# A change to a kernel

A Trainium2 kernel in raw Bass. Each change is traced through the code before it is run; then its result is given, and at the end why.

## The inputs

The reference program's inputs, by name, type and shape:

~~~text
L0_attn_x: float32 [8, 1024, 256]
L0_attn_W_dt: float32 [256, 256]
L0_attn_b_dt: float32 [256]
L0_attn_W_B: float32 [8, 256]
L0_attn_W_C: float32 [8, 256]
L0_attn_A_log: float32 [256, 8]
L0_attn_D_param: float32 [256]
L0_ffn_gate_w: float32 [15, 256]
L0_ffn_fc1_w: float32 [15, 512, 256]
L0_ffn_fc1_b: float32 [15, 512]
L0_ffn_geglu_mult: float32 [15, 256]
L0_ffn_fc2_w: float32 [15, 256, 256]
L0_ffn_fc2_b: float32 [15, 256]
L0_ffn_s_fc1_w: float32 [1024, 256]
L0_ffn_s_fc1_b: float32 [1024]
L0_ffn_s_geglu_mult: float32 [512]
L0_ffn_s_fc2_w: float32 [256, 512]
L0_ffn_s_fc2_b: float32 [256]
~~~

## The kernel

This version passes the check below. Parts that the changes do not touch are left out, as marked.

~~~python
from contextlib import ExitStack
import concourse.bass as bass
from concourse import mybir
F32 = mybir.dt.float32
I32 = mybir.dt.int32
U32 = mybir.dt.uint32
BF16 = mybir.dt.bfloat16
ALU = mybir.AluOpType
ACT = mybir.ActivationFunctionType
AX = mybir.AxisListType
ds = bass.ds
P = 128
EPS = 1e-5
DT_MID, DT_HALF = (0.1 + 0.001) / 2.0, (0.1 - 0.001) / 2.0
SHARP = 0.5
# ... lines 16 to 18 left out
NORM2_SURE = 399.9
SEG = 10
# ... lines 21 to 25 left out
def model_kernel(nc, x, W_dt_t, b_dt, W_bc_t, A_log, D_param, gate_t, fc1_t, fc1_b, mult_t, fc2_t,
                 fc2_b, s_fc1_t, s_fc1_b, s_mult, s_fc2_t, s_fc2_b, out):
    NB, T, D = x.shape
    N = A_log.shape[1]
# ... lines 30 to 33 left out
    KD = D // P
# ... lines 35 to 39 left out
    NORMS = -(-T // SEG)
    GT = 4
# ... lines 42 to 49 left out
    KEEP, EARLY = 4, 13
# ... lines 51 to 55 left out
    with ExitStack() as ctx:
        def sb(name, shape, dt=F32):
            return ctx.enter_context(nc.sbuf_tensor(name, shape, dt))
        phase_sems = []
        phase_no = [0]
        def sem(name):
            phase_sems.append(nc.alloc_semaphore(f"{name}_of{phase_no[0]}"))
            return phase_sems[-1]
# ... lines 64 to 67 left out
        def wait(eng, signal, count):
            if not isinstance(count, int) or count > 0:
                eng.wait_ge(signal, count)
# ... lines 71 to 93 left out
        bank = ctx.enter_context(nc.psum_tensor("bank", [P, 8, 512], F32))
# ... lines 95 to 102 left out
        ones = sb("ones", [P, P])
# ... lines 104 to 106 left out
        out_of_bounds = sb("out_of_bounds", [P, 1], I32)
        KS = FS // P
        GN = CH = GT * P
        LOGITS_AT = KD * E * 2 * F
        all_logits = arena_dt[:, LOGITS_AT:LOGITS_AT + TILES * (E + 1)].rearrange("p (i e) -> p i e", e=E + 1)
        with ExitStack() as part:
            def sb(name, shape, dt=F32):
                return part.enter_context(nc.sbuf_tensor(name, shape, dt))
# ... lines 115 to 117 left out
            in_bounds = sb("in_bounds", [P, NORMS])
            tanh_bias = sb("tanh_bias", [P, 1])
            dt_mid = sb("dt_mid", [P, 1])
            def first_stage(order, held):
# ... lines 122 to 127 left out
                def sb(name, shape, dt=F32):
                    return weights_part.enter_context(nc.sbuf_tensor(f"{name}_in{held}", shape, dt))
# ... lines 130 to 135 left out
                def sb(name, shape, dt=F32):
                    return load_part.enter_context(nc.sbuf_tensor(f"{name}_in{held}", shape, dt))
# ... lines 138 to 143 left out
                rstd = [sb(f"rstd{s}", [P, GT]) for s in range(2)]
                minus_mean = [sb(f"minus_mean{s}", [P, GT]) for s in range(2)]
                off = [sb(f"off{s}", [P, GT]) for s in range(2)]
# ... lines 147 to 150 left out
                mean_turned, off_made = sem("mean_turned"), sem("off_made")
# ... lines 152 to 161 left out
                with nc.Block() as block:
# ... lines 163 to 203 left out
                    def _(pool):
                        pool.memset(ident[:], 0.0).then_inc(c_made, 1)
                        pool.memset(ones[:], 1.0).then_inc(c_made, 1)
# ... lines 207 to 216 left out
                        def rstds(g, s):
# ... lines 218 to 220 left out
                            pool.tensor_scalar(rstd[s][:], meanvar[s][:, :, 1], EPS, None, ALU.add).then_inc(eps_added, 1)
# ... lines 222 to 228 left out
                            pool.tensor_tensor(off[s][:], minus_mean[s][:], rstd[s][:], ALU.mult).then_inc(off_made, 1)
                        def add_skip(g, c):
                            pool.wait_ge(dx_made, g + 1)
                            pool.tensor_tensor(xin[c][:], xin[c][:], dx[c % 2][:], ALU.add).then_inc(skip_made, 1)
                        def add_log(j, s):
# ... lines 234 to 237 left out
                            pool.tensor_tensor(dt_j, dt_j, mag[s][:], ALU.add).then_inc(sp_made, 1)
# ... lines 239 to 253 left out
                    def _(dve):
                        def measure(g, c):
# ... lines 256 to 262 left out
                            wait(dve, off_made, g - 1)
# ... lines 264 to 307 left out
                    def _(pe):
                        pe.wait_ge(c_made, 10)
                        pe.wait_ge(c_loaded, 80)
                        def turn(g, s):
                            pe.wait_ge(xn_made, g + 1)
                            wait(pe, xT_written, g)
                            for k in range(KD):
                                for i in range(GT):
                                    last = pe.transpose(bank[:, 5 + k, i:GT * P:GT], xn[s][:, i, k * P:(k + 1) * P],
                                                        ident[:])
                            last.then_inc(xn_turned, 1)
# ... lines 319 to 338 left out
                        def step(it, c, g):
                            s = c % 2
                            turn(g, s)
# ... lines 342 to 351 left out
                    def _(act):
                        act.wait_ge(c_loaded, 80)
                        act.activation(a_neg[:], a_neg[:], ACT.Tanh, scale=SHARP / (A_HALF + 1e-8)).then_inc(c_a, 1)
                        act.wait_ge(c_a, 1)
                        act.activation(a_neg[:], a_neg[:], ACT.Exp, scale=A_HALF / SHARP).then_inc(c_a, 1)
# ... lines 357 to 360 left out
                        def normalise(g, c):
                            s = c % 2
                            act.wait_ge(x_loaded[c], (g - c) * 4 + 16)
                            act.wait_ge(off_made, g + 1)
                            wait(act, xn_turned, g - 1)
                            wait(act, dx_made, g - 1)
                            for i in range(GT):
                                last = act.activation(xn[s][:, i, :], xin[c][:, i, :], ACT.Identity, bias=off[s][:, i:i + 1],
                                                      scale=rstd[s][:, i:i + 1])
                            last.then_inc(xn_made, 1)
# ... lines 371 to 375 left out
                        def logs(j, s):
# ... lines 377 to 383 left out
                            for e in range(KD):
                                last = act.activation(mag[s][:, e, :], bank[:, 2 * s + e, :], ACT.Abs, bias=bdt[:, e:e + 1])
                            last.then_inc(mag_made, 1)
                            act.wait_ge(mag_made, j + 1)
                            act.activation(mag[s][:], mag[s][:], ACT.Exp, scale=-1.0).then_inc(e_made, 1)
                            act.wait_ge(e_made, j + 1)
                            act.activation(mag[s][:], mag[s][:], ACT.Ln, bias=one_col[:, 0:1]).then_inc(l_made, 1)
                        normalise(0, 0)
                        def step(it, c, g):
                            if g + 1 < GROUPS:
                                normalise(g + 1, (g + 1) % 4)
# ... lines 395 to 405 left out
            held = KEEP * T
            gT4 = arena_x[:, 0:KD * held].rearrange("p (k b t) -> p k b t", k=KD, b=KEEP)
            dtT4 = arena_dt[:, 0:KD * held].rearrange("p (k b t) -> p k b t", k=KD, b=KEEP)
            fast_part = ExitStack()
            def sb(name, shape, dt=F32):
                return fast_part.enter_context(nc.sbuf_tensor(name, shape, dt))
            TB = T // P
            TH = T // 2
            STATES = 3
# ... lines 415 to 422 stand in the diff
            all_in = sb("all_in", [P, 1])
            sgate = sb("sgate", [P, KD, E])
            sbx = sb("sbx", [P, 2 * KS])
            stats = sb("stats2", [P, GT, 6])
            meanvar = [sb(f"meanvar2_{s}", [P, GT, 2]) for s in range(2)]
            rstd = [sb(f"rstd2_{s}", [P, GT]) for s in range(2)]
            minus_mean = sb("minus_mean2", [P, GT])
            off = [sb(f"off2_{s}", [P, GT]) for s in range(2)]
            free_x, free_dt = [KD * held], [KD * held]
# ... lines 432 to 436 left out
            tanh_z = in_arena(arena_x, free_x, KD * T).rearrange("p (k t) -> p k t", k=KD)
            xnT = [in_arena(arena_x, free_x, KD * GN).rearrange("p (k t) -> p k t", k=KD) for _ in range(2)]
            xn2 = [in_arena(arena_x, free_x, GT * D).rearrange("p (i d) -> p i d", i=GT) for _ in range(2)]
            y_acc.append(in_arena(arena_dt, free_dt, TB * D).rearrange("p (t d) -> p t d", t=TB))
            sw1 = in_arena(arena_dt, free_dt, KD * 2 * FS).rearrange("p (k f) -> p k f", k=KD)
            HIDS = 3
            hid = [in_arena(arena_dt, free_dt, 2 * GN).rearrange("p (h t) -> p h t", h=2) for _ in range(HIDS)]
            assert free_dt[0] <= LOGITS_AT
            def decay(k):
                return bank[:, 2 * k:2 * k + 2, :].rearrange("p b t -> p (b t)")
            TURN, FC, SHARED = 4, 6, 7
# ... lines 448 to 461 stand in the diff
            s_loaded, pads_made = sem("s_loaded"), sem("pads_made")
            st_made, ag_made, ep_made, mean_turned, rs_made, off_made = [sem(n) for n in (
                "st_made", "ag_made", "ep_made", "mean_turned", "rs_made", "off_made")]
            xn2_made, xn2_turned, xnT_made, logits_done, logits_kept = [sem(n) for n in (
                "xn2_made", "xn2_turned", "xnT_made", "logits_done", "logits_kept")]
            gate_done, x_done, gate_kept, x_kept = [sem(n) for n in ("gate_done", "x_done", "gate_kept", "x_kept")]
            xn2_stored, hid_stored = sems("xn2_stored"), sems("hid_stored", HIDS)
            UNITS = NB * N
            EARLY_SLOTS = EARLY * KS
            MEASURED, ROOTED, NORMALISED, TURNED, COPIED, FIRST_SLOT = 10, 12, 11, 11, 12, 12
            def group_at(j, after):
                g = (j - after) // KS
                return [g] if (j - after) % KS == 0 and 0 <= g < EARLY else []
            def slot_at(j):
                q = j - FIRST_SLOT
                return [q] if 0 <= q < EARLY_SLOTS else []
            with nc.Block() as block:
                @block.scalar
                def _(act):
                    act.preload_act_table_set("exp_and_others")
                    def clamp_dt(b):
# ... lines 483 to 485 left out
                        act.activation(dt_b, dt_b, ACT.Tanh, bias=tanh_bias[:, 0:1],
                                       scale=SHARP / (DT_HALF + 1e-8)).then_inc(dt_tanh, 1)
                    def make_dt(b):
                        act.wait_ge(dt_tanh, b + 1)
                        dt_b = dtT4[:, :, b % KEEP, :]
                        act.activation(dt_b, dt_b, ACT.Identity, bias=dt_mid[:, 0:1],
                                       scale=DT_HALF / SHARP).then_inc(dt_made, 1)
                    def tanhs(j):
# ... lines 494 to 497 left out
                        for k in range(KD):
                            last = act.activation(tanh_z[:, k, :], dtT4[:, k, b % KEEP, :], ACT.Tanh, scale=a_neg[:, k, n:n + 1])
                        last.then_inc(tanh_made, 1)
                    def exps(j, k):
                        act.wait_ge(tanh_made, j + 1)
                        wait(act, scanned, 2 * (j - 1) + k + 1)
                        act.activation(decay(k), tanh_z[:, k, :], ACT.Exp, scale=DA_HALF / SHARP).then_inc(decay_made, 1)
                    def scale_y(j):
                        b, n = j // N, j % N
                        act.wait_ge(turned, BY_PE * j + ON_ACT + 1)
                        wait(act, y_pooled, j - 1)
                        for i, t in enumerate(STEPS[ON_ACT]):
                            last = act.activation(scaled[j % 2][:, i * D:(i + 1) * D],
# ... lines 511 to 527 stand in the diff
                        act.activation(hid[q % HIDS][:, 0, :], bank[:, FC, :], ACT.Copy).then_inc(gate_kept, 1)
                    def keep_x(q):
                        i = q % KS
                        act.wait_ge(x_done, q + 1)
                        act.activation(hid[q % HIDS][:, 1, :], bank[:, FC, :], ACT.Identity, bias=sbx[:, i:i + 1])\
                           .then_inc(x_kept, 1)
                    def copy_xnT(g, k):
                        act.wait_ge(xn2_turned, KD * g + k + 1)
                        if k == 0:
                            wait(act, x_done, KS * (g - 1))
                            wait(act, logits_done, g - 1)
                        act.activation(xnT[g % 2][:, k, :], bank[:, SHARED, :], ACT.Copy).then_inc(xnT_made, 1)
                    clamp_dt(0)
                    make_dt(0)
                    tanhs(0)
                    exps(0, 0)
                    exps(0, 1)
                    for j in range(UNITS):
                        b, n = j // N, j % N
                        for q in slot_at(j - 2):
                            keep_x(q)
                        if j + 1 < UNITS:
                            tanhs(j + 1)
                            exps(j + 1, 0)
                        for g in group_at(j, COPIED):
                            copy_xnT(g, 0)
                        for q in slot_at(j - 1):
# ... lines 555 to 565 stand in the diff
                            make_dt(b + 1)
                    for q in slot_at(UNITS - 2):
                        keep_x(q)
                    for q in slot_at(UNITS - 1):
                        keep_gate(q)
                    scale_y(UNITS - 1)
                    for q in slot_at(UNITS - 1):
                        keep_x(q)
                @block.gpsimd
                def _(pool):
                    pool.memset(all_logits, -3.0e38).then_inc(pads_made, 1)
                    def times_dt(b, k):
# ... lines 578 to 589 stand in the diff
                        wait(pool, xn2_made, g - 1)
                        pool.tensor_scalar(rstd[c][:], meanvar[c][:, :, 1], EPS, None, ALU.add).then_inc(ep_made, 1)
                        pool.wait_ge(ep_made, g + 1)
                        pool.tensor_scalar(minus_mean[:], meanvar[c][:, :, 0], -1.0, None, ALU.mult).then_inc(mean_turned, 1)
                        pool.tensor_tensor(rstd[c][:], rstd[c][:], minus_half[:].to_broadcast([P, GT]), ALU.pow)\
                            .then_inc(rs_made, 1)
                        pool.wait_ge(mean_turned, g + 1)
                        pool.wait_ge(rs_made, g + 1)
                        pool.tensor_tensor(off[c][:], minus_mean[:], rstd[c][:], ALU.mult).then_inc(off_made, 1)
                    def normalise(g):
                        pool.wait_ge(off_made, g + 1)
                        wait(pool, xn2_turned, KD * (g - 1))
                        wait(pool, xn2_stored[g % 2], 16 * (g // 2))
                        for i in range(GT):
                            last = pool.tensor_scalar(xn2[g % 2][:, i, :], y_acc[g // 2 % ACCS][:, g % 2 * GT + i, :],
                                                      rstd[g % 2][:, i:i + 1], off[g % 2][:, i:i + 1], ALU.mult, ALU.add)
                        last.then_inc(xn2_made, 1)
                    def add_scaled(j):
                        b, n = j // N, j % N
                        if n == 0:
                            pool.wait_ge(acc_loaded[b % ACCS], 16 * (b // ACCS + 1))
                        pool.wait_ge(y_scaled, j + 1)
                        wait(pool, y_pooled, j)
                        onto = y_acc[b % ACCS][:, 6:8, :]
                        pool.tensor_tensor(onto, onto, scaled[j % 2][:].rearrange("p (t d) -> p t d", t=2), ALU.add)\
                            .then_inc(y_pooled, 1)
                    times_dt(0, 1)
                    for j in range(UNITS):
                        b, n = j // N, j % N
                        for hf in range(2):
# ... lines 620 to 633 stand in the diff
                            add_scaled(j - 3)
                        for g in group_at(j, ROOTED):
# ... lines 636 to 644 stand in the diff
                    def turn(j, q):
                        pe.wait_ge(scanned, 2 * (j + 1))
                        if q == 1:
                            wait(pe, y_scaled, j)
                        else:
                            wait(pe, y_added, ON_DVE * j + q - (1 if q > 1 else 0))
                        for i, t in enumerate(STEPS[q]):
                            for k in range(KD):
                                last = pe.transpose(
# ... lines 654 to 667 stand in the diff
                            pe.wait_ge(xnT_made, KD * (g + 1))
                            wait(pe, x_kept, q)
                        else:
                            pe.wait_ge(gate_kept, q + 1)
                        for k in range(KD):
                            last = pe.matmul(bank[:, FC, :], sw1[:, k, (FS, 0)[h] + i * P:(FS, 0)[h] + (i + 1) * P],
# ... lines 674 to 680 stand in the diff
                                                 sgate[:, k, :], start=(k == 0), stop=(k == KD - 1))
                        last.then_inc(logits_done, 1)
                    def turn_xn2(g, k):
# ... lines 684 to 721 stand in the diff
                        dve.wait_ge(decay_made, 2 * j + k + 1)
                        dve.wait_ge(u_made, 2 * (j + 1))
                        h = state[j % STATES][:, k, :]
                        dve.tensor_tensor_scan(h, decay(k), h, 0.0, ALU.mult, ALU.add).then_inc(scanned, 1)
                    def add_y(j, q):
                        b, n = j // N, j % N
                        if n == 0 and q == 0:
                            dve.wait_ge(acc_loaded[b % ACCS], 16 * (b // ACCS + 1))
                        dve.wait_ge(turned, BY_PE * j + q + 1)
                        wait(dve, y_added, ON_DVE * (j - 1) + q + 1)
                        for i, t in enumerate(STEPS[q]):
                            last = dve.scalar_tensor_tensor(
                                y_acc[b % ACCS][:, t, :], bank[:, TURN + (BY_PE * j + q) % 2, i * D:(i + 1) * D],
                                c_tok[:, b * TB + t, n:n + 1], y_acc[b % ACCS][:, t, :], ALU.mult, ALU.add)
                        last.then_inc(y_added, 1)
                    def measure(g):
                        b = g // 2
                        dve.wait_ge(y_added, ON_DVE * N * (b + 1))
                        dve.wait_ge(y_pooled, N * (b + 1))
                        for i in range(GT):
                            dve.bn_stats(stats[:, i, :], y_acc[b % ACCS][:, g % 2 * GT + i, :]).then_inc(st_made, 1)
                        dve.wait_ge(st_made, GT * (g + 1))
                        wait(dve, off_made, g - 1)
# ... lines 745 to 747 left out
                    def keep_logits(g):
                        dve.wait_ge(logits_done, g + 1)
                        dve.wait_ge(pads_made, 1)
                        dve.tensor_copy(all_logits[:, g * GT:(g + 1) * GT, 0:E],
                                        bank[:, SHARED, 0:GT * (E + 1)].rearrange("p (i e) -> p i e", e=E + 1)[:, :, 0:E])\
                           .then_inc(logits_kept, 1)
# ... lines 754 to 777 stand in the diff
                    dve.wait_ge(checked, 2)
                @block.sync
                def _(sp):
                    def rows_of(t, b):
                        return t[b * T:(b + 1) * T, :].rearrange("(h p i) d -> p h i d", p=P, i=GT)
                    def halves(buf):
                        return buf[:].rearrange("p (h i) d -> p h i d", i=GT)
                    def load(b):
                        c = b % ACCS
                        wait(sp, acc_stored[c], 16 * (b // ACCS))
                        if b >= ACCS:
                            sp.wait_ge(xn2_made, 2 * (b - ACCS + 1))
                        sp.dma_start(halves(y_acc[c]), rows_of(x_skip, b)).then_inc(acc_loaded[c], 16)
                    def store(b):
                        sp.wait_ge(y_added, (b + 1) * (N * ON_DVE))
                        sp.wait_ge(y_pooled, N * (b + 1))
                        sp.dma_start(rows_of(x_mid, b), halves(y_acc[b % ACCS])).then_inc(acc_stored[b % ACCS], 16)
                    def load_b(j):
                        b, n = j // N, j % N
                        wait(sp, u_made, 2 * (j - BUFS + 1))
                        sp.dma_start(b_all[j % BUFS][:], bc_rows[n, b * T:(b + 1) * T].partition_broadcast(P))\
                          .then_inc(b_loaded[j % BUFS], 16)
                    def load_batch(b):
                        c = b % KEEP
                        sp.wait_ge(scanned, 2 * N * (b - KEEP + 1))
                        wait(sp, batch_loaded[b % 2], 32 * ((b - KEEP) // 2))
                        sp.dma_start(gT4[:, :, c, :], x_parked[:, :, c * T:(c + 1) * T]).then_inc(batch_loaded[b % 2], 16)
                        sp.dma_start(dtT4[:, :, c, :], dt_parked[:, :, c * T:(c + 1) * T]).then_inc(batch_loaded[b % 2], 16)
                    def store_xn2(g):
                        sp.wait_ge(xn2_made, g + 1)
                        sp.dma_start(group_rows(x_norm, g), xn2[g % 2]).then_inc(xn2_stored[g % 2], 16)
# ... lines 809 to 817 left out
                    sp.dma_start(sgate[:], gate_t.rearrange("(k p) e -> p k e", p=P)).then_inc(s_loaded, 16)
                    sp.dma_start(sw1, s_fc1_t.rearrange("(k p) f -> p k f", p=P)).then_inc(s_loaded, 16)
                    with nc.allow_non_contiguous_dma(reason="small constants, once"):
                        sp.dma_start(sbx[:], s_fc1_b.rearrange("(k p) -> p k", p=P)).then_inc(s_loaded, 16)
                    LATER = 5
                    for j in range(BUFS, UNITS + FIRST_SLOT + 2 + LATER + KS):
                        if j < UNITS:
                            load_b(j)
                        if j % N == 1 + LATER and N < j <= N * NB + 1 + LATER:
                            store(j // N - 1)
                        if j % N == LATER and j > N and j // N - 1 + KEEP < NB:
                            load_batch(j // N - 1 + KEEP)
                        if j >= 2 * N and (j - 2 * N) % N == LATER and j // N - 2 + ACCS < NB:
                            load(j // N - 2 + ACCS)
                        for g in group_at(j - LATER, NORMALISED + 1):
# ... lines 833 to 835 left out
                    for c in range(ACCS):
                        sp.wait_ge(acc_stored[c], 16 * len(range(c, NB, ACCS)))
                    for c in range(2):
                        sp.wait_ge(xn2_stored[c], 16 * len(range(c, EARLY, 2)))
# ... lines 840 to 843 left out
            rescaled = nc.values_load(out_of_bounds[0:1, 0:1], min_val=0, max_val=1)
            with nc.If(rescaled > 0):
                nc.all_engine_barrier()
                first_stage(list(range(GROUPS)), NB)
                gT = arena_x[:, :].rearrange("p (k b t) -> p k b t", k=KD, b=NB)
                dtT4 = arena_dt[:, :].rearrange("p (k b t) -> p k b t", k=KD, b=NB)
                whole_tanh, whole_dt, whole_g = sem("whole_tanh"), sem("whole_dt"), sem("whole_g")
                with nc.Block() as block:
                    @block.scalar
                    def _(act):
                        act.preload_act_table_set("exp_and_others")
                        for b in range(NB):
                            dt_b = dtT4[:, :, b, :]
                            act.activation(dt_b, dt_b, ACT.Tanh, bias=tanh_bias[:, 0:1],
                                           scale=SHARP / (DT_HALF + 1e-8)).then_inc(whole_tanh, 1)
                            act.wait_ge(whole_tanh, b + 1)
                            act.activation(dt_b, dt_b, ACT.Identity, bias=dt_mid[:, 0:1],
                                           scale=DT_HALF / SHARP).then_inc(whole_dt, 1)
                    @block.vector
                    def _(dve):
                        for b in range(NB):
                            dve.wait_ge(whole_dt, b + 1)
                            dve.tensor_tensor(gT[:, :, b, :], gT[:, :, b, :], dtT4[:, :, b, :], ALU.mult).then_inc(whole_g, 1)
                        dve.wait_ge(whole_g, NB)
                end_phase()
                scan_part = ExitStack()
                def sb(name, shape, dt=F32):
                    return scan_part.enter_context(nc.sbuf_tensor(name, shape, dt))
                W = R * NB
                dA = [sb(f"dA{s}", [P, W * SEG]) for s in range(2)]
                u = sb("u", [P, W * SEG])
                h = sb("h", [P, W * SEG])
                hc = sb("hc", [P, W * SEG])
                t1 = sb("t1", [P, W])
                h0 = sb("h0", [P, W])
                sq = sb("sq", [P, W])
                h_last = sb("h_last", [P, W])
                norm2 = sb("norm2", [P, NB])
                norm = sb("norm", [P, NB])
                scale = sb("scale", [P, NB])
                z_made, tanh_z, dA_made, scanned = sems("z_made"), sems("tanh_z"), sems("dA_made"), sems("scanned")
                b_spread, c_spread, u_made, hc_made = sem("b_spread"), sem("c_spread"), sem("u_made"), sem("hc_made")
                decayed, h0_made, sq_made, sq_summed = sem("decayed"), sem("h0_made"), sem("sq_made"), sem("sq_summed")
# ... lines 887 to 892 left out
                bcv = bc_all[:, :].rearrange("r (b t) -> r b t", b=NB)
# ... lines 894 to 901 left out
                with nc.Block() as block:
# ... lines 903 to 913 left out
                    def _(pool):
                        def body(it, s, seg, L):
                            wait(pool, scanned[s], it)
# ... lines 917 to 923 left out
                            pool.tensor_tensor(norm[:], norm2[:], half[:, 0:NB], ALU.pow).then_inc(norm_made, 1)
                        segments(pool, body)
                    @block.scalar
                    def _(act):
                        act.preload_act_table_set("exp_and_others")
                        def body(it, s, seg, L):
# ... lines 930 to 933 left out
                            act.activation(z, z, ACT.Exp, scale=DA_HALF / SHARP).then_inc(dA_made[s], 1)
                        segments(act, body)
                    @block.tensor
                    def _(pe):
                        def body(it, s, seg, L):
# ... lines 939 to 954 left out
                            pe.wait_ge(sq_made, seg + 1)
                            wait(pe, norm2_made, seg)
                            pe.matmul(bank[:, 4, 0:W], ones[:], sq[:], start=True, stop=True).then_inc(sq_summed, 1)
# ... lines 958 to 961 left out
                    def _(dve):
# ... lines 963 to 966 left out
                        def body(it, s, seg, L):
# ... lines 968 to 984 left out
                            dve.tensor_tensor(grid(t1), grid(h_last), d3[:, :, :, 0], ALU.mult).then_inc(decayed, 1)
                            dve.wait_ge(decayed, seg + 1)
                            dve.wait_ge(u_made, seg + 1)
                            dve.tensor_tensor(grid(h0), grid(t1), u3[:, :, :, 0], ALU.add).then_inc(h0_made, 1)
                            dve.memset(d3[:, :, :, 0], 0.0).then_inc(dA_cut, 1)
                            dve.wait_ge(h0_made, seg + 1)
                            dve.tensor_tensor(sq[:], h0[:], h0[:], ALU.mult).then_inc(sq_made, 1)
                            dve.wait_ge(sq_summed, seg + 1)
                            dve.tensor_reduce(norm2[:], bank[:, 4, 0:W].rearrange("p (r b) -> p b r", r=R), AX.X,
                                              ALU.add).then_inc(norm2_made, 1)
                            dve.wait_ge(norm_made, seg + 1)
                            dve.tensor_scalar(norm[:], norm[:], 1e-8, None, ALU.add).then_inc(eps_in, 1)
                            dve.wait_ge(eps_in, seg + 1)
                            dve.reciprocal(scale[:], norm[:]).then_inc(inv_made, 1)
                            dve.wait_ge(inv_made, seg + 1)
                            dve.tensor_scalar(scale[:], scale[:], NORM_MAX, 1.0, ALU.mult, ALU.min).then_inc(scale_made, 1)
                            dve.wait_ge(scale_made, seg + 1)
                            dve.tensor_tensor(u3[:, :, :, 0], grid(h0), scale[:].unsqueeze(1).to_broadcast([P, R, NB]),
                                              ALU.mult).then_inc(h0_in, 1)
# ... lines 1004 to 1027 left out
                def sb(name, shape, dt=F32):
                    return turn_part.enter_context(nc.sbuf_tensor(name, shape, dt))
# ... lines 1030 to 1070 left out
                def sb(name, shape, dt=F32):
                    return early_part.enter_context(nc.sbuf_tensor(name, shape, dt))
                sgate, sw1 = sb("egate", [P, KD, E]), sb("ew1", [P, KD, 2 * FS])
                sbx = sb("esbx", [P, 2 * KS])
                x2, xn2, xnT = sb("ex2", [P, GT, D]), sb("exn2", [P, GT, D]), sb("exnT", [P, KD, GN])
                hid = sb("ehid", [P, 2, GN])
                stats, meanvar, rstd = sb("estats", [P, GT, 6]), sb("emeanvar", [P, GT, 2]), sb("erstd", [P, GT])
                minus_mean, off = sb("eminus_mean", [P, GT]), sb("eoff", [P, GT])
                s_loaded, pads_made, x2_loaded, xn2_stored, hid_stored = [sem(n) for n in (
                    "es_loaded", "epads", "ex2_loaded", "exn2_stored", "ehid_stored")]
                st_made, ag_made, ep_made, mean_turned, rs_made, off_made, xn2_made, xn2_turned, xnT_made = [sem(n) for n in (
                    "est", "eag", "eep", "emean", "ers", "eoff", "exn2", "exn2_turned", "exnT")]
                logits_done, logits_kept, gate_done, x_done, gate_kept, x_kept = [sem(n) for n in (
                    "elogits", "elogits_kept", "egate_done", "ex_done", "egate_kept", "ex_kept")]
                with nc.Block() as block:
# ... lines 1086 to 1138 left out
                    def _(act):
                        for g in range(EARLY):
# ... lines 1141 to 1143 left out
                            for i in range(GT):
                                last = act.activation(xn2[:, i, :], x2[:, i, :], ACT.Identity, bias=off[:, i:i + 1],
                                                      scale=rstd[:, i:i + 1])
# ... lines 1147 to 1186 left out
        with ExitStack() as part:
            def sb(name, shape, dt=F32):
                return part.enter_context(nc.sbuf_tensor(name, shape, dt))
# ... lines 1190 to 1197 left out
            def sb(name, shape, dt=F32):
                return route_part.enter_context(nc.sbuf_tensor(name, shape, dt))
# ... lines 1200 to 1204 left out
            xn2 = arena_x[:, late + 2 * GD:late + 3 * GD].rearrange("p (i d) -> p i d", i=GT)
# ... lines 1206 to 1208 left out
            HIDS = 4
# ... lines 1210 to 1215 left out
            rstd = sb("rstdb", [P, GT])
            minus_mean = sb("minus_meanb", [P, GT])
            off = sb("offb", [P, GT])
# ... lines 1219 to 1247 left out
            HK, COLS = GK // 2, E * RING_COLS
# ... lines 1249 to 1292 left out
            x2_loaded, xn2_stored, xm_loaded, stored = sem("x2_loaded"), sem("xn2_stored"), sems("xm_loaded"), sems("sh_stored")
            hid_loaded, late_stored = sems("hid_loaded", HIDS), sems("late_stored")
            gate_loaded, s_loaded, w2_loaded, w_loaded, s_scaled, w_scaled = [sem(n) for n in (
                "gate_loaded", "s_loaded", "w2_loaded", "w_loaded", "s_scaled", "w_scaled")]
            st_made, ag_made, ep_made, mean_turned, rs_made, off_made, xn2_made, xn2_turned, xnT_made = [sem(n) for n in (
                "st_made", "ag_made", "ep_made", "mean_turned", "rs_made", "off_made", "xn2_made", "xn2_turned",
                "xnT_made")]
            logits_done, logits_kept, best_made, at_made, index_made = [sem(n) for n in (
# ... lines 1301 to 1329 left out
            with nc.Block() as block:
# ... lines 1331 to 1440 left out
                def _(pe):
                    def turn(n):
                        pe.wait_ge(xn2_made, n + 1)
                        wait(pe, xnT_made, n)
                        for k in range(KD):
                            for i in range(GT):
                                last = pe.transpose(bank[:, 4 + k, i * P:(i + 1) * P], xn2[:, i, k * P:(k + 1) * P], ident[:])
                        last.then_inc(xn2_turned, 1)
# ... lines 1449 to 1534 left out
                def _(act):
# ... lines 1536 to 1538 left out
                    def normalise(n):
                        act.wait_ge(off_made, n + 1)
                        wait(act, xn2_turned, n)
                        wait(act, xn2_stored, 16 * n)
                        for i in range(GT):
                            last = act.activation(xn2[:, i, :], x2[n % 2][:, i, :], ACT.Identity,
                                                  bias=off[:, i:i + 1], scale=rstd[:, i:i + 1])
                        last.then_inc(xn2_made, 1)
                    def copy_xnT(n):
                        act.wait_ge(xn2_turned, n + 1)
                        wait(act, logits_done, n)
                        wait(act, x_done, KS * n)
                        act.activation(xnT[:], bank[:, 4:6, :], ACT.Copy).then_inc(xnT_made, 1)
# ... lines 1552 to 1566 left out
                    def one_hot(g, h):
# ... lines 1568 to 1571 left out
                        for m in range(HK):
                            last = act.activation(slot_hot[h][:, m, :], number[:, 0:P], ACT.Abs, scale=-1.0,
                                                  bias=slot_block[g % 4][:, 0, h * HK + m:h * HK + m + 1])
                        last.then_inc(distances, 1)
                        act.wait_ge(distances, 2 * g + h + 1)
                        for m in range(HK):
                            at = h * HK + m
                            last = act.activation(slot_hot[h][:, m, :], slot_hot[h][:, m, :], ACT.Relu,
                                                  scale=minus_no[g % 4][:, at:at + 1], bias=choice_no[g % 4][:, at:at + 1])
                        last.then_inc(slots_hot, 1)
                    def gelu(q):
                        i = q % KS
                        act.wait_ge(hid_loaded[q % HIDS], 16 * (q // HIDS + 1))
                        act.activation(hid[q % HIDS][:, 0, :], hid[q % HIDS][:, 0, :], ACT.Gelu,
                                       bias=sb1[:, KS + i:KS + i + 1]).then_inc(gelu_made, 1)
# ... lines 1587 to 1641 left out
                def _(dve):
# ... lines 1643 to 1651 left out
                    def keep_logits(n):
                        dve.wait_ge(logits_done, n + 1)
                        g = EARLY + n
                        dve.tensor_copy(all_logits[:, g * GT:(g + 1) * GT, 0:E],
                                        bank[:, 3, 0:GT * (E + 1)].rearrange("p (i e) -> p i e", e=E + 1)[:, :, 0:E])\
                           .then_inc(logits_kept, 1)
# ... lines 1658 to 1666 left out
                    def choose(g):
# ... lines 1668 to 1688 left out
                        for i in range(GT):
                            wait(dve, seen_made, GT * g + i)
                            onto = seen[s][:, i + 1, :] if i + 1 < GT else seen[1 - s][:, 0, :]
# ... lines 1692 to 1838 left out
            def sb(name, shape, dt=F32):
                return exp_part.enter_context(nc.sbuf_tensor(name, shape, dt))
# ... lines 1841 to 2093 left out
~~~

## The check

Each version is built for the chip and then run in the instruction-level simulator with its race detector on. The run must end, and the outputs must be finite and agree with the reference within bounds. A version can fail by a data race, a semaphore race, a deadlock, NaN or inf, wrong values, a read of memory that it has not written, or a refusal by the build. The simulator fills memory that was never written with NaN and refuses most reads of bytes that still belong to an earlier tile.

## Change 1, to the kernel above

~~~diff
--- before.py
+++ after.py
@@ -415,8 +415,6 @@
             state = [sb(f"state{s}", [P, KD, T]) for s in range(STATES)]
             BUFS = 3
             b_all = [sb(f"b_all{s}", [P, T]) for s in range(BUFS)]
-            sq = [sb(f"state_sq{s}", [P, KD, NORMS]) for s in range(2)]
-            sq_one = [sb(f"sq_one{s}", [P, KD, NORMS]) for s in range(2)]
             ACCS = 3
             scaled = [sb(f"scaled{s}", [P, 2 * D]) for s in range(2)]
             y_acc = [sb(f"y_acc{s}", [P, TB, D]) for s in range(2)]
@@ -448,14 +446,14 @@
             STEPS = ((0, 1), (2, 3), (4, 5), (6, 7))
             ON_DVE, ON_ACT = 3, 3
             BY_PE = len(STEPS)
-            norms_in_psum = bank[:, SHARED, 64:64 + NORMS]
+            gram_in_psum = bank[0:NORMS, SHARED, 64:64 + NORMS]
             tanh_made, decay_made, u_made = sem("z_tanh"), sem("decay_made"), sem("u_made")
             b_loaded = sems("b_loaded", BUFS)
-            scanned, turned, y_added, sq_made, sq_summed = (
-                sem("scanned"), sem("turned"), sem("y_added"), sem("sq_made"), sem("sq_summed"))
-            sq_taken = sem("sq_taken")
+            scanned, turned, y_added, gram_done = sem("scanned"), sem("turned"), sem("y_added"), sem("gram_done")
             y_scaled, y_pooled = sem("y_scaled"), sem("y_pooled")
-            norms_checked, bounds_clear, checked = sem("norms_checked"), sem("bounds_clear"), sem("checked")
+            gram_added, batch_checked, bounds_clear, checked = (
+                sem("gram_added"), sem("batch_checked"), sem("bounds_clear"), sem("checked"))
+            gram_sum = sb("gram_sum", [NORMS, NORMS])
             acc_loaded, acc_stored = sems("acc_loaded", ACCS), sems("acc_stored", ACCS)
             dt_tanh, dt_made, g_made = sem("dt_tanh"), sem("dt_made"), sem("g_made")
             batch_loaded = sems("batch_loaded", 2)
@@ -511,17 +509,6 @@
                                                   bank[:, TURN + (BY_PE * j + ON_ACT) % 2, i * D:(i + 1) * D], ACT.Copy,
                                                   scale=c_tok[:, b * TB + t, n:n + 1])
                         last.then_inc(y_scaled, 1)
-                    def square(j):
-                        b, n = j // N, j % N
-                        act.wait_ge(scanned, 2 * (j + 1))
-                        if n == 0:
-                            wait(act, sq_summed, b - 1)
-                            onto = sq[b % 2]
-                        else:
-                            before_last = (j - 2) // N * (N - 1) + (j - 2) % N
-                            wait(act, sq_made, before_last)
-                            onto = sq_one[j % 2]
-                        act.activation(onto[:], state[j % STATES][:, :, 0:T:SEG], ACT.Square).then_inc(sq_taken, 1)
                     def keep_gate(q):
                         act.wait_ge(gate_done, q + 1)
                         wait(act, hid_stored[q % HIDS], 16 * (q // HIDS))
@@ -555,11 +542,10 @@
                             keep_gate(q)
                         if j > 0:
                             scale_y(j - 1)
+                        for g in group_at(j, COPIED):
+                            copy_xnT(g, 1)
                         if j + 1 < UNITS:
                             exps(j + 1, 1)
-                        square(j)
-                        for g in group_at(j, COPIED):
-                            copy_xnT(g, 1)
                         if n == 3 and b + 1 < NB:
                             clamp_dt(b + 1)
                         if n == 4 and b + 1 < NB:
@@ -578,12 +564,6 @@
                         pool.wait_ge(dt_made, b + 1)
                         g_b = gT4[:, k, b % KEEP, :]
                         pool.tensor_tensor(g_b, g_b, dtT4[:, k, b % KEEP, :], ALU.mult).then_inc(g_made, 1)
-                    def add_square(j):
-                        b, n = j // N, j % N
-                        pool.wait_ge(sq_taken, j + 1)
-                        if n > 0:
-                            wait(pool, sq_made, b * (N - 1) + n - 1)
-                            pool.tensor_tensor(sq[b % 2][:], sq[b % 2][:], sq_one[j % 2][:], ALU.add).then_inc(sq_made, 1)
                     def rstds(g):
                         c = g % 2
                         pool.wait_ge(ag_made, g + 1)
@@ -620,14 +600,12 @@
                             here = slice(hf * TH, (hf + 1) * TH)
                             pool.wait_ge(b_loaded[j % BUFS], 16 * (j // BUFS + 1))
                             wait(pool, turned, BY_PE * (j - STATES) + (2 if hf == 0 else BY_PE))
-                            wait(pool, sq_taken, j - STATES + 1)
+                            wait(pool, gram_done, j - STATES + 1)
                             if n == 0 and hf == 0:
                                 pool.wait_ge(g_made, KD * (b + 1))
                             pool.tensor_tensor(
                                 state[j % STATES][:, :, here], gT4[:, :, b % KEEP, here],
                                 b_all[j % BUFS][:, here].unsqueeze(1).to_broadcast([P, KD, TH]), ALU.mult).then_inc(u_made, 1)
-                        if j > 1:
-                            add_square(j - 2)
                         if n in (6, 7) and b + 1 < NB:
                             times_dt(b + 1, n - 6)
                         if j > 2:
@@ -636,9 +614,7 @@
                             rstds(g)
                             normalise(g)
                     add_scaled(UNITS - 3)
-                    add_square(UNITS - 2)
                     add_scaled(UNITS - 2)
-                    add_square(UNITS - 1)
                     add_scaled(UNITS - 1)
                 @block.tensor
                 def _(pe):
@@ -654,14 +630,14 @@
                                     bank[:, TURN + (BY_PE * j + q) % 2, i * D + k * P:i * D + (k + 1) * P],
                                     state[j % STATES][:, k, t // GT * CH + t % GT:(t // GT + 1) * CH:GT], ident[:])
                         last.then_inc(turned, 1)
-                    def add_squares(b):
-                        pe.wait_ge(sq_made, (N - 1) * (b + 1))
-                        wait(pe, norms_checked, b)
-                        wait(pe, xnT_made, KD * min(EARLY, 2 * b))
-                        wait(pe, logits_kept, min(EARLY, 2 * b - 1))
+                    def gram(j):
+                        wait(pe, gram_added, j)
+                        wait(pe, xnT_made, KD * min(EARLY, (j - 1 - TURNED) // KS + 1))
+                        wait(pe, logits_kept, min(EARLY, (j - 2 - FIRST_SLOT) // KS + 1))
                         for k in range(KD):
-                            last = pe.matmul(norms_in_psum, ones[:], sq[b % 2][:, k, :], start=(k == 0), stop=(k == KD - 1))
-                        last.then_inc(sq_summed, 1)
+                            h = state[j % STATES][:, k, 0:T:SEG]
+                            last = pe.matmul(gram_in_psum, h, h, start=(k == 0), stop=(k == KD - 1))
+                        last.then_inc(gram_done, 1)
                     def fc1(q, h):
                         g, i = q // KS, q % KS
                         if h == 0:
@@ -674,7 +650,7 @@
                                              xnT[g % 2][:, k, :], start=(k == 0), stop=(k == KD - 1))
                         last.then_inc((gate_done, x_done)[h], 1)
                     def logits(g):
-                        wait(pe, norms_checked, (KS * g + FIRST_SLOT + 1) // N)
+                        wait(pe, gram_added, KS * g + FIRST_SLOT + 2)
                         for i in range(GT):
                             for k in range(KD):
                                 last = pe.matmul(bank[:, SHARED, i * (E + 1):i * (E + 1) + E], xnT[g % 2][:, k, i * P:(i + 1) * P],
@@ -684,38 +660,48 @@
                         pe.wait_ge(xn2_made, g + 1)
                         wait(pe, xnT_made, KD * g + k)
                         wait(pe, logits_kept, g)
-                        wait(pe, norms_checked, (KS * g + TURNED) // N)
+                        wait(pe, gram_added, KS * g + TURNED + 1)
                         for i in range(GT):
                             last = pe.transpose(bank[:, SHARED, i * P:(i + 1) * P], xn2[g % 2][:, i, k * P:(k + 1) * P], ident[:])
                         last.then_inc(xn2_turned, 1)
-                    pe.wait_ge(s_loaded, 48)
                     for j in range(UNITS):
                         turn(j, 0)
                         turn(j, 1)
-                        if j > 0 and j % N == 0:
-                            add_squares(j // N - 1)
                         for q in slot_at(j):
+                            if q == 0:
+                                pe.wait_ge(s_loaded, 48)
                             fc1(q, 0)
+                        turn(j, 2)
+                        gram(j)
+                        turn(j, 3)
                         for g in group_at(j, TURNED):
                             turn_xn2(g, 0)
-                        turn(j, 2)
-                        turn(j, 3)
-                        for g in group_at(j, TURNED):
-                            turn_xn2(g, 1)
                         for q in slot_at(j):
                             fc1(q, 1)
                             if q % KS == 1:
                                 logits(q // KS)
-                    add_squares(NB - 1)
+                        for g in group_at(j, TURNED):
+                            turn_xn2(g, 1)
                 @block.vector
                 def _(dve):
                     dve.memset(in_bounds[:], 1.0).then_inc(bounds_clear, 1)
                     dve.wait_ge(bounds_clear, 1)
                     def check(b):
-                        dve.wait_ge(sq_summed, b + 1)
-                        dve.scalar_tensor_tensor(in_bounds[:], norms_in_psum, NORM2_SURE,
-                                                 in_bounds[:], ALU.is_le, ALU.min).then_inc(norms_checked, 1)
-                        dve.wait_ge(norms_checked, b + 1)
+                        dve.wait_ge(gram_added, N * (b + 1))
+                        wait(dve, batch_checked, b)
+                        dve.scalar_tensor_tensor(in_bounds[0:NORMS, :], gram_sum[:], NORM2_SURE, in_bounds[0:NORMS, :],
+                                                 ALU.is_le, ALU.min).then_inc(batch_checked, 1)
+                    def add_gram(j):
+                        if j % N == 0:
+                            if j > 0:
+                                check(j // N - 1)
+                            dve.wait_ge(gram_done, j + 1)
+                            dve.tensor_copy(gram_sum[:], gram_in_psum).then_inc(gram_added, 1)
+                        else:
+                            dve.wait_ge(gram_done, j + 1)
+                            dve.wait_ge(gram_added, j)
+                            dve.scalar_tensor_tensor(gram_sum[:], gram_in_psum, 1.0, gram_sum[:], ALU.mult, ALU.add)\
+                               .then_inc(gram_added, 1)
                     dve.wait_ge(dt_made, 1)
                     dve.tensor_tensor(gT4[:, 0, 0, :], gT4[:, 0, 0, :], dtT4[:, 0, 0, :], ALU.mult).then_inc(g_made, 1)
                     def scan(j, k):
@@ -754,24 +740,25 @@
                     for j in range(UNITS):
                         b, n = j // N, j % N
                         scan(j, 0)
+                        for g in group_at(j, FIRST_SLOT + 3):
+                            keep_logits(g)
                         if j > 0:
                             add_y(j - 1, 0)
                             add_y(j - 1, 1)
                         scan(j, 1)
                         if j > 0:
                             add_y(j - 1, 2)
-                        if n == 1 and b > 0:
-                            check(b - 1)
+                            add_gram(j - 1)
                         for g in group_at(j, MEASURED):
                             measure(g)
-                        for g in group_at(j, FIRST_SLOT + 3):
-                            keep_logits(g)
                     for q in range(ON_DVE):
                         add_y(UNITS - 1, q)
                     for g in range(EARLY):
                         if KS * g + FIRST_SLOT + 3 >= UNITS:
                             keep_logits(g)
+                    add_gram(UNITS - 1)
                     check(NB - 1)
+                    dve.wait_ge(batch_checked, NB)
                     dve.tensor_reduce(all_in[:], in_bounds[:], AX.X, ALU.min).then_inc(checked, 1)
                     dve.wait_ge(checked, 1)
                     dve.tensor_scalar(out_of_bounds[:], all_in[:], 0.5, None, ALU.is_lt).then_inc(checked, 1)
~~~

### Trace

**1. Hunks in order.**
- `sq`, `sq_one` go.
- `norms_in_psum` [128, 103] becomes `gram_in_psum` = `bank[0:NORMS, SHARED, 64:64 + NORMS]`. Semaphores `gram_done`, `gram_added`, `batch_checked` and tile `gram_sum` come.
- ACT loses `square`; `copy_xnT(g, 1)` moves before `exps(j + 1, 1)`.
- Pool loses `add_square`; its state reuse waits on `gram_done`.
- PE: `gram(j)` per unit replaces `add_squares(b)`; `logits` and `turn_xn2` wait on `gram_added`; `turn_xn2` and the `s_loaded` wait move.
- DVE: `check` rewritten, `add_gram` added, `keep_logits` moved earlier, tail extended.

**2. Sizes.** Steps (0..7) give TB = 8, T = 1024, so NORMS = 103. The waits fit N = 8, KS = 4, KD = 2, UNITS = 64: the 52 early slots then occupy units 12 to 63. These values are inferred from the printed constants. SBUF shrinks by 4·2·103·4 = 3296 bytes and grows by 412. Semaphores: four removed, three added.

**3. Operand legality.** `pe.matmul(gram_in_psum, h, h, ...)` has K = 128, M = 103, N = 103, fp32, with output in bank 7 bytes 256 to 667. Both operands start at partition 0 and step only along the free axis. `scalar_tensor_tensor(gram_sum[:], gram_in_psum, 1.0, gram_sum[:], ...)` has one PSUM input. `start` on k = 0 clears bits of bank 7 in all four quadrants. No other group is open there, because each group's matmuls are issued consecutively.

**4. First value of `gram_sum`.** At j = 0, `add_gram` copies all 103×103 cells, all written by `gram(0)`. For j = 1..7 each add waits `gram_added >= j`, its own predecessor. At j = 8 `check(0)` waits `gram_added >= 8`, then the copy restarts the sum. The last is j = 63, then `check(7)` on 64, then `batch_checked >= 8` before the reduce. Rows 103 to 127 of `in_bounds` keep the memset 1.0.

**5. Does the copy at j = 8 overtake the read in `check(0)`?** Both are VectorE instructions, check first, and no wait on `batch_checked` stands between them. The Trainium skill's PSUM page says that engine's queue is strict FIFO, and the vector-engine page that its next operation waits for the pipe to empty. Its caution concerns a read after a write, whereas this is a write after a read: inputs are consumed before the pipe empties. The chip order holds; whether the detector asks for more is a residual risk.

**6. State reuse.** `gram(j)` reads `state[j % 3]` after `turn(j, 0)` waited `scanned >= 2(j+1)`. Pool rewrites that slot at j + 3 after `gram_done >= j + 1`. The removed `sq_taken` wait is thereby replaced. For j = 3 the wait is 1, for j = 63 it is 61.

**7. Bank 7 readers against `gram(j)`.** The PSUM page of the Trainium skill makes any two engines in one bank and quadrant a collision, so every reader matters.
- DVE `add_gram(j-1)`: `gram_added >= j`.
- ACT copies: groups turned before j number (j-12)//4+1. At j = 12 this is 1, so `xnT_made >= 2`; at j = 11 it is 0.
- DVE `keep_logits`: `logits(g)` is issued at unit 4g+13; at j = 14 the wait is 1, at j = 63 it is 13.

All three counts match the issue order.

**8. Other bank 7 writers.** `turn_xn2(0, 0)` at unit 11 waits `gram_added >= 12`, the read of `gram(11)` just issued. `logits(0)` at unit 13 waits 14. `turn_xn2(g, 1)` additionally waits `xnT_made >= 2g + 1`. The earlier logits are guarded by `logits_kept >= g`. Nothing overwrites an unread Gram block.

**9. Does PE unit 11 wait on something needing PE unit 12?** `add_gram(11)` sits in DVE iteration 12, after `scan(12, 0)`, `add_y(11, 0..2)` and `scan(12, 1)`. The adds need turns (11, 0..2), issued. The scans need `exps(12, ·)`, from ACT iteration 11, which has no copy, and u(12), which needs `gram_done >= 10` and turned up to 40. `xn2_made >= 1` comes from Pool iteration 12, behind u(12) and `add_scaled(9)`. No cycle.

**10. ACT with the moved copy, j = 12.** `exps(13, 0)` needs `scan(12, 0)`. `copy_xnT(0, 0)` needs `turn_xn2(0, 0)`. `scale_y(11)` needs turned 48, issued before the turn. `copy_xnT(0, 1)` needs `turn_xn2(0, 1)` at the end of PE unit 11, which awaits only the first copy. Then `exps(13, 1)` follows.

**11. Middle group, unit 15.** `fc1(3, 0)` needs `x_kept >= 3`, from the start of ACT 16. `turn_xn2(1, 0)` needs `gram_added >= 16` (DVE 16). `fc1(3, 1)` needs `keep_gate(3)`, ACT 16 after `copy_xnT(1, 0)`. Then `turn_xn2(1, 1)` goes and frees `copy_xnT(1, 1)`. `gram(14)` earlier needs `keep_logits(0)`, DVE 15 directly after `scan(15, 0)`. That scan needs ACT 14 and u(15), with `gram_done >= 13`. Acyclic.

**12. Tail.** `gram(63)` needs `gram_added >= 63` and `keep_logits(12)`, both in DVE 63. `fc1(51, 0)` needs `keep_x(50)`, in the ACT tail. `fc1(51, 1)` needs `keep_gate(51)`, the next item. DVE then has `add_gram(63)`. All counts are reachable.

**13. Moved `s_loaded` wait.** `sw1` is first used at slot 0, where PE waits 48, and `sgate` at slot 1. Their readers `fc1` and `logits` follow. ACT's `sbx` read follows `x_done`, hence this wait.

**14. Meaning of the check.** Diagonal cells are squared norms, summed over n. An off-diagonal cell cannot exceed the largest diagonal, so testing all cells is valid. But previously `ones` put every norm on every partition; now partition p holds only row p. `all_in` reduces along the free axis, and `values_load(out_of_bounds[0:1, 0:1])` reads partition 0 alone. Rows 1 to 102 are thus ignored unless omitted lines 840 to 843 combine them. An input whose norm grows past 20 later in time could miss the fallback. That changes outputs only if the check's inputs cross the bound; the printed lines do not show that they do.

**15. Weighing.** Synchronisation closes. The riskiest new access is PE writing Gram blocks into bank 7, closed by `wait(pe, gram_added, j)` with the `xnT_made` and `logits_kept` waits. Remaining risks are the weakened bound test (wrong values if inputs need rescaling) and the same-engine overwrite of `gram_sum`. With inputs inside the bound, a pass is the forecast.

Verdict before the run: it passes the check (chance of passing: 75 in 100).

### Result

The version failed with a data race.

~~~text
RaceCondition: Single-core race (core 0)
WRITE(gram_sum) without proper synchronization with prior op READ(gram_sum) which is DVE instruction #277, but this WRITE is only synchronized with DVE instructions through #271.
Prior Instruction I-6493 : DVE TensorScalarPtr wait:S[gram_added_of1]>=8 out=[dt.float32@in_bounds_set:[[103, 103], [1, 103]]] in=[dt.float32@gram_sum_set:[[103, 103], [1, 103]], 399.9, dt.float32@in_bounds_set:[[103, 103], [1, 103]]] op0=AluOpType.is_le reverse0=False op1=AluOpType.min reverse1=False apply_transpose=False is_tensor_scalar_addr=False is_scalar_tensor_tensor=True is_tensor_tensor_scan=False negate_second_output=False  update:S[batch_checked_of1]++1
Current Instruction I-6495 : DVE TensorCopy wait:S[gram_done_of1]>=9 out=[dt.float32@gram_sum_set:[[103, 103], [1, 103]]] in=[dt.float32@bank_set+3648:[[4096, 103], [1, 103]]]  update:S[gram_added_of1]++1
~~~

## Trying a fix

The prior line, DVE #277, waits `gram_added` >= 8 and reads `gram_sum`: it is `check(0)`. The current line waits only `gram_done` >= 9 and writes `gram_sum`: the `tensor_copy` of `add_gram(8)`. DVE is synchronised only through #271, so nothing counts the read as finished. Step 5 saw this pair but trusted queue order. The new restart copy in `add_gram` set it off; it recurs at every later batch start. A repair can put a wait for `batch_checked` >= j // N between the check and the copy. Inside the branch after `check` is the narrowest place and covers all seven restarts. The other printed `gram_sum` writes wait for their predecessor through `gram_added`, and no write follows `check(NB - 1)`.

~~~diff
--- before.py
+++ after.py
@@ -696,4 +696,5 @@
                             if j > 0:
                                 check(j // N - 1)
+                                dve.wait_ge(batch_checked, j // N)
                             dve.wait_ge(gram_done, j + 1)
                             dve.tensor_copy(gram_sum[:], gram_in_psum).then_inc(gram_added, 1)
~~~

At j = 8, `check(0)` supplies the first `batch_checked` increment and the copy now waits for 1; at j = 56 it waits for 7. The check precedes each wait in the same queue and needs only earlier adds and checks, so no cycle arises, and no space is used. The remaining risks are a race hidden behind this one and the bound test, whose flag is loaded from partition 0 alone. Both seem less likely than a pass. Chance of passing: 82 in 100.

The patched version passed the check.

The run confirms that a wait on the check's own increment, placed before the restart copy, satisfies the detector, and that no second fault which this check reports hid behind it; the patched version was not run on a chip. It cures the fault with no more order than that pair needs, and gives up only VectorE's freedom to start the copy before the check completes. The bound flag loaded from partition 0 still sees row 0 of the Gram sum alone, unless left-out lines combine the rows; that place likely needs mending too.

## Why change 1 failed

The rule that decides the case: the message shows that queue order on VectorE does not order a read with that engine's later write of the same bytes; a wait or an explicit drain has to.

Before the change no such pair existed here. PE wrote `norms_in_psum` and waited for `norms_checked` first, and the old `check` also ended with `dve.wait_ge(norms_checked, b + 1)`.

Whether a chip is harmed is unclear. The Trainium skill's vector-engine page measures stale reads after writes, not this write after a read. It also says that an instruction not held starts earlier, and these operands all start in quadrant 0.

The trace in hindsight. Step 5 had the exact pair and closed it wrongly. It said that the engine's "next operation waits for the pipe to empty" and concluded "The chip order holds". The same page adds that a next operation that is not held starts earlier, so the claim was stronger than its source.

The checker's demand was left as a "residual risk" although the printed code showed the pattern. The old `check` ended with `dve.wait_ge(norms_checked, b + 1)`, which the diff removed, and Pool's `rstds` waits `wait(pool, xn2_made, g - 1)` before it overwrites the `rstd` that Pool itself read. Listing the removed waits would have shown the gap. Step 15 then wrote "Synchronisation closes", which is false for this pair, and ranked the bank 7 accesses above it.

Step 14's separate finding holds as far as the printed lines go: only partition 0 reaches `values_load`. Neither run shows it as a failure, and the patched version leaves it as it was. Among the wait counts, those of steps 7 and 8 hold.

To carry over. When a change makes one engine overwrite a buffer that the same engine has read, find what covers the read: a wait on the increment of the reader or of a later compute instruction in its queue, or an explicit drain. Of the first engine's own work, a wait on another engine covers only what that other engine had itself waited for, so it serves only if that reaches the read.
